# A change to a kernel

A Trainium2 kernel in raw Bass. Each change is traced through the code before it is run; then its result is given, and at the end why.

## The inputs

From the reference program:

~~~python
kernel_name = 'mk_xattn_ffn_d2_seqx_r8_64a6a6'
~~~

The reference program's inputs, by name, type and shape:

~~~text
x: float32 [4, 512, 128]
ctx_1024: float32 [4, 32, 128]
mask_BxS2_bf1: bool [4, 32]
L0_xattn_Wq: float32 [128, 128]
L0_xattn_bq: float32 [128]
L0_xattn_Wk: float32 [128, 128]
L0_xattn_bk: float32 [128]
L0_xattn_Wv: float32 [128, 128]
L0_xattn_bv: float32 [128]
L0_xattn_Wo: float32 [128, 128]
L0_xattn_bo: float32 [128]
L0_ffn_router_w: float32 [8, 128]
L0_ffn_w1: float32 [8, 128, 512]
L0_ffn_w2: float32 [8, 512, 128]
L1_xattn_Wq: float32 [128, 128]
L1_xattn_bq: float32 [128]
L1_xattn_Wk: float32 [128, 128]
L1_xattn_bk: float32 [128]
L1_xattn_Wv: float32 [128, 128]
L1_xattn_bv: float32 [128]
L1_xattn_Wo: float32 [128, 128]
L1_xattn_bo: float32 [128]
L1_ffn_router_w: float32 [128, 8]
L1_ffn_router_b: float32 [8]
L1_ffn_w1: float32 [8, 128, 1024]
L1_ffn_b1: float32 [8, 1024]
L1_ffn_w2: float32 [8, 512, 128]
L1_ffn_b2: float32 [8, 128]
~~~

## The kernel

This version passes the check below. Parts that the changes do not touch are left out, as marked.

~~~python
from contextlib import ExitStack
import numpy as np
import concourse.bass as bass
from concourse import mybir
from concourse.alu_op_type import AluOpType as ALU
ACT = mybir.ActivationFunctionType
F32 = mybir.dt.float32
F16 = mybir.dt.float16
BF16 = mybir.dt.bfloat16
I32 = mybir.dt.int32
U8 = mybir.dt.uint8
AX = mybir.AxisListType.X
P = 128
BATCH, SEQ, DIM = 4, 512, 128
KEYS, HEADS = 32, 16
# ... lines 16 to 22 stand in the diff
HID = 512
# ... lines 24 to 31 stand in the diff
TOPK = (2, 1)
CONSTS = 22
SLOT_TILES = tuple(k * TILES + EXPERTS - 1 for k in TOPK)
MAXT = max(SLOT_TILES)
MAXI = -(-MAXT // 4) * 4
DMA = 16
CREDIT = BLOCK
def ready(eng, sem, count):
    eng.wait_ge(sem, count + CREDIT)
def free(eng, sem, count):
    eng.wait_ge(sem, count + CREDIT)
def settle(eng, sem):
    eng.sem_inc(sem, 1)
def pipelined(eng, n, stages, block=BLOCK, head=None, tail=None):
    most = max(lag for lag, _ in stages)
    assert most <= block
    def steps(b, count):
        for s in range(count):
            for lag, emit in stages:
                item = b * block + (s - lag)
                if isinstance(item, int) and not 0 <= item < n:
                    continue
                emit(item, (s - lag) % block, b + (s - lag) // block)
            if head and isinstance(b, int) and b == 0:
                head(s)
            if tail and isinstance(b, int) and b * block + s >= n:
                tail(b * block + s - n)
    steps(0, block)
    full = n // block
    with eng.Fori(1, full) as b:
        steps(b, block)
    steps(full, n - full * block + most)
def positive(eng, sem, count):
    if count > 0:
        eng.wait_ge(sem, count)
def build(nc, a, out):
    ctx = ExitStack()
    with ctx:
        def sb(name, shape, dt=F32):
            return ctx.enter_context(nc.sbuf_tensor(name, shape, dt))
        def sem(name):
            return ctx.enter_context(nc.semaphore(name))
        def cols(t, i, w=P):
            return t[:, bass.ds(i * w, w)]
        xn_dram = nc.dram_tensor("xn_rows", [TOKENS, DIM], F32, kind="Internal").ap()
        xx_dram = nc.dram_tensor("xn_x_rows", [TOKENS, 2 * DIM], F32, kind="Internal").ap()
        y_dram = nc.dram_tensor("expert_rows", [2 * TOKENS, DIM], F32, kind="Internal").ap()
        out_rows = out.rearrange("b s d -> (b s) d")
        x = sb("x", [P, TILES * DIM])
# ... lines 81 to 86 stand in the diff
        iota_row = sb("iota_row", [P, P], F16)
        iota_tiles = sb("iota_tiles", [P, MAXT], F16)
        tile_no = sb("tile_no", [P, MAXT])
        prefer = sb("prefer", [P, EXPERTS])
        steps128 = sb("steps128", [P, TILES])
        token1 = sb("token1", [P, 2 * TILES])
        carry = sb("carry", [P, EXPERTS * TILES])
        ones8 = sb("ones8", [P, EXPERTS])
        eps = sb("eps", [P, 1])
        minus_half = sb("minus_half", [P, 1])
        minus_one = sb("minus_one", [P, 1])
        ctx_sb = sb("ctx_sb", [P, DIM])
        ctxT = sb("ctxT", [P, P])
# ... lines 100 to 106 stand in the diff
            wv.append(sb(f"wv{L}", [P, DIM]))
            wo.append(sb(f"wo{L}", [P, DIM]))
            kT.append(sb(f"kT{L}", [P, P]))
            bq.append(sb(f"bq{L}", [P, 1]))
            bk.append(sb(f"bk{L}", [P, 1]))
# ... lines 112 to 118 stand in the diff
        rw_in = sb("rw_in", [EXPERTS, DIM])
        rw = [sb("rw0", [P, EXPERTS]), sb("rw1", [P, EXPERTS])]
        rb = sb("rb", [P, EXPERTS])
        WC = (HID, 2 * HID + 2 * CH)
        w1 = [sb("w1_0", [P, EXPERTS * WC[0]]), sb("w1_1", [P, EXPERTS * WC[1]])]
        w_ring = sb("w_ring", [P, 2 * WC[1]])
        w2 = [sb("w2_0", [P, EXPERTS * HID]), sb("w2_1", [P, EXPERTS * HID])]
        b1_in = sb("b1_in", [EXPERTS * 2 * CH, P])
# ... lines 127 to 129 left out
        bst2 = sb("bst2", [P, GROUP * 6])
        mv2 = sb("mv2", [P, GROUP * 2])
        vareps, rstd, mr, nbias = (sb(n, [P, TILES]) for n in ("vareps", "rstd", "mr", "nbias"))
        vareps2, rstd2, mr2, nbias2 = (sb(n, [P, TILES]) for n in ("vareps2", "rstd2", "mr2", "nbias2"))
        xn = sb("xn", [P, 2 * GW])
        xT = sb("xT", [P, TOKENS])
        xb = sb("xb", [P, BLOCK * DIM])
        qT = sb("qT", [P, 2 * P])
        mx = sb("mx", [P, 2 * HEADS])
# ... lines 139 to 146 stand in the diff
        gexp = sb("gexp", [P, TILES])
        red = sb("red", [P, 8, TILES])
        tmp = sb("tmp", [P, TE])
        tmp2 = sb("tmp2", [P, TE])
# ... lines 151 to 172 left out
        idx_ring = sb("idx_ring", [P, 2 * BLOCK], I32)
        idx2_ring = sb("idx2_ring", [P, 2 * BLOCK], I32)
        rows = sb("rows", [P, BLOCK * 2 * DIM])
        slotsT = sb("slotsT", [P, 2 * P])
        sig, hidT = shifted, probsT
        xkeep = sb("xkeep", [P, BLOCK * DIM])
        yout = xb
        psA = ctx.enter_context(nc.psum_tensor("psA", [P, 4 * 512], F32))
        psB = ctx.enter_context(nc.psum_tensor("psB", [P, 2 * 512], F32))
        psX = ctx.enter_context(nc.psum_tensor("psX", [P, 512], F32))
        psL = ctx.enter_context(nc.psum_tensor("psL", [P, 512], F32))
        def b1_column(r, c):
            return w_ring[:, r * WC[1] + 2 * HID + c:r * WC[1] + 2 * HID + c + 1]
        def ps_scores(r):
# ... lines 187 to 194 stand in the diff
        setup_banks = [psA[:, k * 512:k * 512 + P] for k in range(4)] + [psB[:, 0:P], psB[:, 512:512 + P],
                                                                         psX[:, 0:P], psL[:, 0:P]]
        in_x0, in_x1, in_ctx, in_w0, in_w1, in_b0, in_small = map(sem, (
            "in_x0", "in_x1", "in_ctx", "in_w0", "in_w1", "in_b0", "in_small"))
        in_e0, in_e1, in_bias = map(sem, ("in_e0", "in_e1", "in_bias"))
        consts, zeroed = sem("consts"), sem("zeroed")
# ... lines 201 to 207 stand in the diff
        nb_ready, xT_ps, xT_ready = sem("nb_ready"), sem("xT_ps"), sem("xT_ready")
        xn_ready = [sem("xn_ready_act"), sem("xn_ready_dve")]
# ... lines 210 to 216 stand in the diff
        fnames = ["idx", "idx2", "keep", "w", "T_ps", "xT", "h_ps", "act", "hid", "y_ps", "y"]
        F = [{n: sem(f"f_{n}_{L}") for n in fnames} for L in range(2)]
        gathered = [[sem(f"gathered{L}_{u}") for u in range(BLOCK)] for L in range(2)]
        written = [[sem(f"written{L}_{u}") for u in range(BLOCK)] for L in range(2)]
        R = [{n: sem(f"r_{n}_{L}") for n in ("gap", "exp", "onehot", "prefix", "hots", "table", "index", "experts", "sindex")}
             for L in range(2)]
# ... lines 223 to 230 stand in the diff
            "gpsimd": (("idx", "idx2"), ("idx", "idx2")), "tensor": (("T_ps", "h_ps", "y_ps"),) * 2,
            "scalar": (("xT", "hid", "y"), ("xT", "act")), "vector": (("w",), ("w", "keep", "hid", "y")),
        }
        def give_credit(eng, name):
            for n in makers[name]:
                eng.sem_inc(A[n], CREDIT)
            for L in range(2):
                for n in expert_makers[name][L]:
                    eng.sem_inc(F[L][n], CREDIT)
        block = ctx.enter_context(nc.Block())
# ... lines 241 to 253 stand in the diff
            sp.dma_start(b1_in[:, :], a["L1_ffn_b1"].rearrange("e (c p) -> (e c) p", p=P)).then_inc(in_bias, 16)
            for L, s_in in ((0, in_e0), (1, in_e1)):
                n1 = HID * (L + 1)
                sp.dma_start(w1[L][:, :].rearrange("p (e n) -> p e n", n=WC[L])[:, :, 0:n1],
# ... lines 258 to 267 stand in the diff
                            sp.dma_start(ybuf[:, ((g % 2) * 2 + k) * GW:((g % 2) * 2 + k + 1) * GW]
                                         .rearrange("p (t d) -> p t d", d=DIM), y_rows[:, k, g]).then_inc(y_in[g % 2], 16)
                dst = xn_dram if L == 0 else xx_dram[:, 0:DIM]
# ... lines 271 to 281 stand in the diff
                    sp.wait_ge(written[L][u], 16 * (g + 1))
                    sp.sem_inc(landed, 1)
                pipelined(sp, SLOT_TILES[L], [(0, landed_rows)])
        @block.gpsimd
        def _(pool):
            give_credit(pool, "gpsimd")
            pool.memset(ident[:, :], 0.0).then_inc(zeroed, 1)
            pool.memset(headmask[:, :], 1.0).then_inc(zeroed, 1)
            pool.memset(groupmask[:, :], 1.0).then_inc(zeroed, 1)
# ... lines 291 to 293 left out
            pool.memset(onesb[:, :], 1.0).then_inc(consts, 1)
# ... lines 295 to 301 left out
            pool.affine_select(out=ident[:, :], in_=ident[:, :], compare_op=ALU.not_equal, fill=1.0, base=0,
                               pattern=[[-1, P]], channel_multiplier=1).then_inc(consts, 1)
            for m, n, w in ((headmask, HEADS, HD), (groupmask, HPC, KEYS)):
# ... lines 305 to 307 left out
            for m, n, w in ((headmask, HEADS, HD), (groupmask, HPC, KEYS)):
                pool.affine_select(out=m[:, :], in_=m[:, :], compare_op=ALU.is_ge, fill=0.0, base=w - 1,
                                   pattern=[[w, n]], channel_multiplier=-1).then_inc(consts, 1)
            pool.affine_select(out=before[:, :], in_=before[:, :], compare_op=ALU.is_gt, fill=0.0, base=0,
                               pattern=[[1, P]], channel_multiplier=-1).then_inc(consts, 1)
            pool.affine_select(out=carry[:, :], in_=carry[:, :], compare_op=ALU.not_equal, fill=0.0, base=0,
                               pattern=[[0, EXPERTS], [1, TILES]], channel_multiplier=0).then_inc(consts, 1)
# ... lines 315 to 321 stand in the diff
                for b in range(first, BATCH):
                    pool.tensor_tensor(kbd[L][:, b * HK:(b + 1) * HK].rearrange("p (h k) -> p h k", h=HEADS),
                                       kT[L][:, b * KEYS:(b + 1) * KEYS].unsqueeze(1).to_broadcast([P, HEADS, KEYS]),
                                       headmask[:, :].unsqueeze(2).to_broadcast([P, HEADS, KEYS]),
                                       ALU.mult).then_inc(kbd_ready[L], 1)
# ... lines 327 to 331 left out
            for L in range(2):
                D, N0 = A, L * TILES
                def norm_terms(g):
                    c = slice(g * GROUP, (g + 1) * GROUP)
                    m = mv[:, :].rearrange("p (t k) -> p k t", k=2)
                    pool.wait_ge(mv_ready, N0 + GROUP * (g + 1))
                    link(pool.tensor_tensor(vareps[:, c], m[:, 1, c], eps[:, :].to_broadcast([P, GROUP]), ALU.add))
                    link(pool.tensor_tensor(rstd[:, c], vareps[:, c], minus_half[:, :].to_broadcast([P, GROUP]), ALU.pow))
                    link(pool.tensor_tensor(mr[:, c], m[:, 0, c], rstd[:, c], ALU.mult))
                    pool.tensor_tensor(nbias[:, c], mr[:, c], minus_one[:, :].to_broadcast([P, GROUP]), ALU.mult
                                       ).then_inc(nb_ready, 1)
                def residual(i, u, g):
                    free(pool, D["x1"], N0 + i + 1 - BLOCK)
                    pool.tensor_tensor(xb[:, u * DIM:(u + 1) * DIM], cols(x, i), bo[L][:, :], ALU.add
                                       ).then_inc(D["xb"], 1)
                def norm_terms2(i, u, g):
                    if u != GROUP - 1:
                        return
                    G0 = L * GROUPS
                    c = bass.ds(g * GROUP, GROUP)
                    m = mv2[:, :].rearrange("p (t k) -> p k t", k=2)
                    ready(pool, D["mv2"], N0 + i + 1)
                    pool.tensor_tensor(vareps2[:, c], m[:, 1, :], eps[:, :].to_broadcast([P, GROUP]), ALU.add
                                       ).then_inc(D["veps2"], 1)
                    ready(pool, D["veps2"], G0 + g + 1)
                    pool.tensor_tensor(rstd2[:, c], vareps2[:, c], minus_half[:, :].to_broadcast([P, GROUP]), ALU.pow
                                       ).then_inc(D["rstd2"], 1)
                    ready(pool, D["rstd2"], G0 + g + 1)
                    pool.tensor_tensor(mr2[:, c], m[:, 0, :], rstd2[:, c], ALU.mult).then_inc(D["mr2"], 1)
                    ready(pool, D["mr2"], G0 + g + 1)
                    pool.tensor_tensor(nbias2[:, c], mr2[:, c], minus_one[:, :].to_broadcast([P, GROUP]), ALU.mult
# ... lines 363 to 366 left out
                for g in range(GROUPS):
                    norm_terms(g)
                pool.wait_ge(mv_ready, N0 + TILES)
                if L == 0:
                    pool.wait_ge(in_b0, 16 * 4)
                pipelined(pool, TILES, [(1, residual), (4, norm_terms2)])
                if L == 0:
# ... lines 374 to 376 left out
                    pool.tensor_scalar(maskrow[0:1, :].rearrange("p (b h k) -> p b h k", b=BATCH, h=HEADS),
                                       maskf[0:1, :].rearrange("p (b k) -> p b k", b=BATCH).unsqueeze(2)
                                       .to_broadcast([1, BATCH, HEADS, KEYS]),
                                       -1.0, -FILL, ALU.add, ALU.mult).then_inc(mrow_ready, 1)
                NT = SLOT_TILES[L]
# ... lines 382 to 384 left out
                if L == 1:
                    pool.wait_ge(stored_x, 16 * GROUPS)
                W = (L + 1) * DIM
                src = xn_dram if L == 0 else xx_dram
                def fetch(name, ring, table, j, u, g):
                    if u % 4 == 0:
                        pool.tensor_copy(ring[:, u:u + 4], table[:, bass.ds(j, 4)]).then_inc(F[L][name], 1)
                    return 2 * g + u // 4 + 1
                def gather(j, u, g):
# ... lines 394 to 400 left out
                    pool.indirect_dma_start(rows[:, v * W:(v + 1) * W], None, src,
                                            bass.IndirectOffsetOnAxis(ap=idx_ring[:, u:u + 1], axis=0)
                                            ).then_inc(gathered[L][v], 16)
                dst, rows_out = (y_dram, 2 * TOKENS) if L == 0 else (out_rows, TOKENS)
                last_row = pool.to_reg(rows_out - 1)
                def scatter(j, u, g):
                    v = u % BLOCK
                    if isinstance(j, int) and j == 0:
                        pool.wait_ge(R[L]["sindex"], 1)
                    ready(pool, F[L]["y"], j + 1)
                    fetched = fetch("idx2", idx2_ring, sidx[L], j, u, g)
                    ready(pool, F[L]["idx2"], fetched)
                    settle(pool, waited["gpsimd"])
                    pool.indirect_dma_start(dst, bass.IndirectOffsetOnAxis(ap=idx2_ring[:, u:u + 1], axis=0),
# ... lines 415 to 417 left out
                pipelined(pool, NT, [(0, gather), (6, scatter)], block=2 * BLOCK)
# ... lines 419 to 422 left out
        def _(act):
# ... lines 424 to 427 left out
            for L, s_in in ((0, in_b0), (1, in_small)):
                act.dma_start(bk[L][:, :], column(a[f"L{L}_xattn_bk"])).then_inc(s_in, 16)
                act.dma_start(bv[L][:, :], row(a[f"L{L}_xattn_bv"])).then_inc(s_in, 16)
                act.dma_start(bq[L][:, :], column(a[f"L{L}_xattn_bq"])).then_inc(s_in, 16)
                act.dma_start(bo[L][:, :], row(a[f"L{L}_xattn_bo"])).then_inc(s_in, 16)
# ... lines 433 to 437 left out
            for L in range(2):
                D, N0 = A, L * TILES
                def normalise(n, rs, nb):
                    def emit(g):
                        if n % 2 == 0:
                            act.wait_ge(nb_ready, L * GROUPS + g + 1)
                        else:
                            ready(act, D["nb2"], L * GROUPS + g + 1)
                        positive(act, xT_ps, GROUPS * n + g - 1)
                        if g >= 2 and n % 2:
                            act.wait_ge(stored[g % 2], 16 * (2 * L + g // 2))
                        for t in range(GROUP // 2):
                            i = g * GROUP + t
                            act.activation(xn[:, ((g % 2) * GROUP + t) * P:((g % 2) * GROUP + t + 1) * P],
                                           x[:, i * DIM:(i + 1) * DIM], ACT.Identity, bias=nb[:, i:i + 1],
                                           scale=rs[:, i:i + 1]).then_inc(xn_ready[0], 1)
                    return emit
                def evac_x(n):
                    def emit(g):
                        act.wait_ge(xT_ps, GROUPS * n + g + 1)
                        act.activation(xT[:, g * GW:(g + 1) * GW], ps_group[n % 2][g], ACT.Copy).then_inc(xT_ready, 1)
                    return emit
                def evac_q(i, u, g):
                    r = u % 2
                    ready(act, D["q_ps"], N0 + i + 1)
                    free(act, D["s_ps"], N0 + i - 1)
                    act.activation(qT[:, r * P:(r + 1) * P], ps_q, ACT.Identity, bias=bq[L][:, 0:1]).then_inc(D["qT"], 1)
                def exp(i, u, g):
                    r = u % 2
                    ready(act, D["sh"], N0 + i + 1)
                    free(act, D["pT_ps"], N0 + i - 1)
                    act.activation(probs[:, r * HK:(r + 1) * HK], shifted[:, r * HK:(r + 1) * HK], ACT.Exp,
                                   scale=SCALE).then_inc(D["p"], 1)
                def evac_p(i, u, g):
                    r = u % 2
                    ready(act, D["pT_ps"], N0 + i + 1)
# ... lines 474 to 484 stand in the diff
                norm1(1)
                def normalise_next(k):
                    if k + 1 < GROUPS:
                        evac1(k + 1)
                    if k + 2 < GROUPS:
                        norm1(k + 2)
                if L == 0:
                    act.wait_ge(in_b0, 16 * 4)
                norm, evac = normalise(2 * L + 1, rstd2, nbias2), evac_x(2 * L + 1)
                def normalise_rest(k):
# ... lines 495 to 502 stand in the diff
                    act.activation(gexp[:, :], tmp[:, 0:TILES], ACT.Exp).then_inc(R[L]["exp"], 1)
                NT = SLOT_TILES[L]
                E = F[L]
                def gelu(j, u, g):
                    r = u % 2
                    ready(act, E["h_ps"], j + 1)
                    free(act, E["y_ps"], j - 1)
                    act.activation(hidT[:, r * HID:(r + 1) * HID], psA[:, r * 512:r * 512 + HID], ACT.Gelu
                                   ).then_inc(E["hid"], 1)
                def sigmoid(j, u, g):
                    r = u % 2
                    ready(act, E["h_ps"], j + 1)
                    free(act, E["hid"], j - 1)
                    for c in range(CH):
                        last = act.activation(sig[:, r * HID + c * P:r * HID + (c + 1) * P],
                                              psA[:, (2 * r + 1) * 512 + c * P:(2 * r + 1) * 512 + (c + 1) * P],
                                              ACT.Sigmoid, bias=b1_column(r, CH + c))
                    last.then_inc(E["act"], 1)
                def evac_slots(j, u, g):
                    r = u % 2
                    ready(act, E["T_ps"], j + 1)
                    free(act, E["h_ps"], j - 1)
                    act.activation(slotsT[:, r * P:(r + 1) * P], ps_slots[r], ACT.Copy).then_inc(E["xT"], 1)
                def evac_y(j, u, g):
                    ready(act, E["y_ps"], j + 1)
                    free(act, landed, j + 1 - BLOCK)
                    act.activation(yout[:, u * DIM:(u + 1) * DIM], ps_rows[u % 2], ACT.Copy
                                   ).then_inc(E["y"], 1)
                if L == 0:
                    pipelined(act, NT, [(0, evac_slots), (1, gelu), (2, evac_y)])
                else:
                    pipelined(act, NT, [(0, evac_slots), (1, sigmoid)])
        @block.vector
        def _(dve):
# ... lines 537 to 549 left out
            def setup_keys_values(L):
                setup_evac(lambda ps: V.tensor_scalar(kT[L][:, :], ps, bk[L][:, 0:1], None, ALU.add))
                if L == 1:
                    dve.wait_ge(sb_set, evac[0])
                    dve.wait_ge(mask_ready, 1)
                    link(V.tensor_tensor(kT[1][:, :], kT[1][:, :], maskf[:, :], ALU.mult))
                    dve.sem_inc(kT_ready, 1)
                else:
                    dve.wait_ge(sb_set, evac[0])
                    dve.sem_inc(kT_ready, 1)
                    V.tensor_tensor(kbd[L][:, 0:HK].rearrange("p (h k) -> p h k", h=HEADS),
                                    kT[L][:, 0:KEYS].unsqueeze(1).to_broadcast([P, HEADS, KEYS]),
                                    headmask[:, :].unsqueeze(2).to_broadcast([P, HEADS, KEYS]),
                                    ALU.mult).then_inc(kbd_ready[L], 1)
# ... lines 564 to 578 stand in the diff
                    setup_evac(lambda ps: V.tensor_copy(t[1][:, :], ps))
                setup_keys_values(1)
                setup_evac(lambda ps: V.tensor_copy(
                    w1[1][:, :].rearrange("p (e n) -> p e n", n=WC[1])[:, :, 2 * HID:],
                    ps[:, 0:EXPERTS * 2 * CH].rearrange("p (e c) -> p e c", e=EXPERTS)))
                dve.wait_ge(sb_set, evac[0])
            def stats(L, g):
                tiles = range(g * GROUP, (g + 1) * GROUP)
                if L == 1:
                    dve.wait_ge(y_in[g % 2], 32 * (g // 2 + 1))
                    for k in range(2):
                        for t, i in enumerate(tiles):
                            xi = x[:, i * DIM:(i + 1) * DIM]
                            if k == 1:
                                dve.wait_ge(x_half, i + 1)
                            V.scalar_tensor_tensor(xi, ybuf[:, (((g % 2) * 2 + k) * GROUP + t) * DIM:
                                                            (((g % 2) * 2 + k) * GROUP + t + 1) * DIM],
                                                   gate[k][:, i:i + 1], xi, ALU.mult, ALU.add
# ... lines 597 to 603 stand in the diff
                for i in tiles:
                    V.bn_aggr(mv[:, 2 * i:2 * i + 2], bst[:, 6 * i:6 * i + 6]).then_inc(mv_ready, 1)
            def normalise_half(n, rs, nb):
                def emit(g):
                    L = n // 2
                    if n % 2 == 0:
                        dve.wait_ge(nb_ready, L * GROUPS + g + 1)
                    else:
                        ready(dve, A["nb2"], L * GROUPS + g + 1)
                    positive(dve, xT_ps, GROUPS * n + g - 1)
                    if g >= 2 and n % 2:
                        dve.wait_ge(stored[g % 2], 16 * (2 * L + g // 2))
                    for t in range(GROUP // 2, GROUP):
                        i = g * GROUP + t
                        V.tensor_scalar(xn[:, ((g % 2) * GROUP + t) * P:((g % 2) * GROUP + t + 1) * P],
                                        x[:, i * DIM:(i + 1) * DIM], rs[:, i:i + 1], nb[:, i:i + 1],
                                        ALU.mult, ALU.add).then_inc(xn_ready[1], 1)
# ... lines 621 to 623 left out
            V.tensor_copy(ctxrep[:, :].rearrange("p (b r k) -> p b r k", b=BATCH, r=HPC),
                          ctxT[:, :].rearrange("p (b k) -> p b k", b=BATCH).unsqueeze(2)
                          .to_broadcast([P, BATCH, HPC, KEYS])).then_inc(rep_ready, 1)
# ... lines 627 to 630 left out
            for L in range(2):
                D, N0 = A, L * TILES
# ... lines 633 to 638 left out
                def stats_next(k):
                    if k + 2 < GROUPS:
                        stats(L, k + 2)
                    if k + 1 < GROUPS:
                        half(k + 1)
                def shift(i, u, g):
                    r = u % 2
                    sc = ps_scores(r).rearrange("p (h k) -> p h k", h=HEADS)
                    ready(dve, D["s_ps"], N0 + i + 1)
                    V.tensor_reduce(mx[:, r * HEADS:(r + 1) * HEADS], sc, axis=AX, op=ALU.max).then_inc(D["mx"], 1)
                    ready(dve, D["mx"], N0 + i + 1)
                    free(dve, D["p"], N0 + i - 1)
                    V.tensor_tensor(shifted[:, r * HK:(r + 1) * HK].rearrange("p (h k) -> p h k", h=HEADS), sc,
                                    mx[:, r * HEADS:(r + 1) * HEADS].unsqueeze(2).to_broadcast([P, HEADS, KEYS]),
# ... lines 653 to 667 stand in the diff
                    V.tensor_tensor(cols(x, i), ps_y, xb[:, u * DIM:(u + 1) * DIM], ALU.add).then_inc(D["x1"], 1)
                    ready(dve, D["x1"], N0 + i + 1)
                    if u == 0:
                        free(dve, D["mr2"], L * GROUPS + g)
                    settle(dve, waited["vector"])
                    V.bn_stats(bst2[:, 6 * u:6 * u + 6], cols(x, i)).then_inc(D["stat2"], 1)
                    ready(dve, D["stat2"], N0 + i + 1)
                    settle(dve, waited["vector"])
                    V.bn_aggr(mv2[:, 2 * u:2 * u + 2], bst2[:, 6 * u:6 * u + 6]).then_inc(D["mv2"], 1)
                pipelined(dve, TILES, [(1, shift), (3, normalise), (4, add)],
                          head=stats_next, tail=normalise_half(2 * L + 1, rstd2, nbias2))
                K = TOPK[L]
                NT = SLOT_TILES[L]
# ... lines 681 to 684 left out
                def over_e(t):
                    return t.unsqueeze(2).to_broadcast([P, TILES, EXPERTS])
                SUM, RM = red[:, 0, :], red[:, 1, :]
                dve.wait_ge(logit, N0 + TILES)
                if L == 0:
                    link(V.tensor_copy(lg[:, :], psL[:, 0:TE]))
                else:
                    link(V.tensor_tensor(te(lg[:, :]), te(psL[:, 0:TE]),
                                         rb[:, :].unsqueeze(1).to_broadcast([P, TILES, EXPERTS]), ALU.add))
                tops = [red[:, 4, :], red[:, 5, :]]
                for k in range(K):
                    link(V.tensor_reduce(tops[k], te(lg[:, :]), axis=AX, op=ALU.max))
                    link(V.tensor_tensor(te(tmp[:, :]), te(lg[:, :]), over_e(tops[k]), ALU.is_equal))
                    link(V.tensor_tensor(te(tmp2[:, :]), te(tmp[:, :]),
                                         prefer[:, :].unsqueeze(1).to_broadcast([P, TILES, EXPERTS]), ALU.mult))
                    link(V.tensor_reduce(RM, te(tmp2[:, :]), axis=AX, op=ALU.max))
                    link(V.tensor_tensor(te(oh[k][:, :]), te(tmp2[:, :]), over_e(RM), ALU.is_equal))
                    if k + 1 < K:
                        link(V.scalar_tensor_tensor(lg[:, :], oh[k][:, :], -3e38, lg[:, :], ALU.mult, ALU.add))
# ... lines 704 to 708 left out
                if K == 2:
                    V.tensor_tensor(tmp[:, 0:TILES], tops[1], tops[0], ALU.subtract).then_inc(R[L]["gap"], 1)
                    dve.wait_ge(R[L]["exp"], 1)
                    link(V.tensor_scalar(SUM, gexp[:, :], 1.0, None, ALU.add))
                    link(V.reciprocal(gate[0][:, :], SUM))
                    link(V.tensor_tensor(gate[1][:, :], gexp[:, :], gate[0][:, :], ALU.mult))
                dve.wait_ge(R[L]["prefix"], 1)
                link(V.tensor_copy(et(tot[:, :]), psL[:, 256:256 + TE].rearrange("p (t e) -> p e t", e=EXPERTS)))
                link(V.tensor_tensor_scan(incl[:, :], carry[:, :], tot[:, :], 0.0, ALU.mult, ALU.add))
                count = et(incl[:, :])[:, :, TILES - 1]
                link(V.tensor_tensor(et(cmp[:, :]), count.unsqueeze(2).to_broadcast([P, EXPERTS, TILES]),
                                     steps128[:, :].unsqueeze(1).to_broadcast([P, EXPERTS, TILES]), ALU.is_gt))
                ntile, upto, base = (etile[:, k, :] for k in range(3))
                link(V.tensor_reduce(ntile, et(cmp[:, :]), axis=AX, op=ALU.add))
                link(V.tensor_tensor_scan(upto, ones8[:, :], ntile, 0.0, ALU.mult, ALU.add))
                link(V.tensor_tensor(base, upto, ntile, ALU.subtract))
                link(V.tensor_tensor(tot[:, :], incl[:, :], tot[:, :], ALU.subtract))
                link(V.scalar_tensor_tensor(et(incl[:, :]), base.unsqueeze(2).to_broadcast([P, EXPERTS, TILES]),
                                            float(P), et(tot[:, :]), ALU.mult, ALU.add))
                link(V.tensor_tensor(te(slotmat[:, :]), te(psL[:, 128:128 + TE]),
                                     incl[:, :].rearrange("p (e t) -> p t e", t=TILES), ALU.add))
                for k in range(K):
                    link(V.tensor_tensor(tmp[:, :], slotmat[:, :], oh[k][:, :], ALU.mult))
# ... lines 732 to 764 left out
                def copy_weights(j, u, g):
# ... lines 766 to 774 left out
                    if L == 1:
# ... lines 776 to 778 left out
                        V.tensor_tensor(xkeep[:, u * DIM:(u + 1) * DIM], rows[:, (2 * u + 1) * DIM:(2 * u + 2) * DIM],
                                        b2[:, bass.ds(e * DIM, DIM)], ALU.add).then_inc(E["keep"], 1)
                def glu(j, u, g):
# ... lines 782 to 784 left out
                    for c in range(CH):
                        w = slice(r * HID + c * P, r * HID + (c + 1) * P)
                        last = V.scalar_tensor_tensor(hidT[:, w], psA[:, 2 * r * 512 + c * P:2 * r * 512 + (c + 1) * P],
                                                      b1_column(r, c), sig[:, w], ALU.add, ALU.mult)
                    last.then_inc(E["hid"], 1)
                def residual(j, u, g):
                    ready(dve, E["y_ps"], j + 1)
                    ready(dve, E["keep"], j + 1)
                    free(dve, landed, SLOT_TILES[0] + j + 1 - BLOCK)
# ... lines 794 to 796 left out
                if L == 0:
                    pipelined(dve, NT, [(0, copy_weights)])
                else:
                    dve.wait_ge(in_bias, 32)
                    pipelined(dve, NT, [(0, copy_weights), (1, glu), (2, residual)])
        @block.tensor
        def _(pe):
            give_credit(pe, "tensor")
            T = nc.tensor
# ... lines 806 to 812 left out
            def setup_keys_values(L):
                setup(lambda d: T.matmul(d, wk[L][:, :], ctxT[:, :], start=True, stop=True))
                for b in range(BATCH):
                    setup(lambda d: T.matmul(d, ctxrep[:, b * P:(b + 1) * P], wv[L][:, :], start=True, stop=True))
            def setup_layer1():
                ready(pe, F[0]["y"], SLOT_TILES[0])
                for k in range(4):
                    setup(lambda d: T.transpose(d, wload[:, k * DIM:(k + 1) * DIM], ident[:, :]))
# ... lines 821 to 823 left out
                setup(lambda d: T.transpose(d[:, 0:EXPERTS * 2 * CH], b1_in[:, :],
                                            ident[0:EXPERTS * 2 * CH, 0:EXPERTS * 2 * CH]))
# ... lines 826 to 828 left out
            setup(lambda d: T.transpose(d, ctx_sb[:, :], ident[:, :]))
# ... lines 830 to 834 left out
            setup(lambda d: T.transpose(d[:, 0:EXPERTS], rw_in[:, :], ident[0:EXPERTS, 0:EXPERTS]))
            pe.wait_ge(sb_set, done[0])
            for L in range(2):
                D, N0 = A, L * TILES
                def transpose_x(n):
                    def emit(g):
                        before_it = g - 1 if n % 2 else g
                        positive(pe, xT_ready, GROUPS * n + before_it)
                        for t in range(GROUP):
                            pe.wait_ge(xn_ready[t // 2], (TILES * n + GROUP * g) // 2 + t % 2 + 1)
                            last = T.transpose(ps_group[n % 2][g][:, t * P:(t + 1) * P],
                                               xn[:, ((g % 2) * GROUP + t) * P:((g % 2) * GROUP + t + 1) * P],
                                               ident[:, :])
                        last.then_inc(xT_ps, 1)
                    return emit
                def logits(g):
                    pe.wait_ge(xT_ready, GROUPS * (2 * L + 1) + g + 1)
                    for i in range(g * GROUP, (g + 1) * GROUP):
                        T.matmul(psL[:, i * EXPERTS:(i + 1) * EXPERTS], xT[:, i * P:(i + 1) * P], rw[L][:, :],
                                 start=True, stop=True).then_inc(logit, 1)
                def queries(i, u, g):
                    free(pe, D["qT"], N0 + i)
                    T.matmul(ps_q, wq[L][:, :], cols(xT, i), start=True, stop=True).then_inc(D["q_ps"], 1)
                def scores(i, u, g):
# ... lines 859 to 867 stand in the diff
                    ready(pe, D["p"], N0 + i + 1)
                    free(pe, D["pT"], N0 + i - 1)
                    for c in range(CH):
                        last = T.transpose(ps_probsT(r)[:, c * P:(c + 1) * P],
                                           probs[:, r * HK + c * P:r * HK + (c + 1) * P], ident[:, :])
                    last.then_inc(D["pT_ps"], 1)
                def values(i, u, g):
# ... lines 875 to 893 stand in the diff
                first = transpose_x(2 * L)
# ... lines 895 to 901 stand in the diff
                def transpose_next(k):
                    if k + 1 < GROUPS:
                        first(k + 1)
                    else:
                        pe.wait_ge(xT_ready, GROUPS * (2 * L + 1))
                def transpose_rest(k):
                    if k == 1:
                        ready(pe, D["sh"], N0 + TILES)
                    if k >= 1:
# ... lines 911 to 917 stand in the diff
                NT = SLOT_TILES[L]
                pe.wait_ge(R[L]["onehot"], 1)
                T.matmul(psL[:, 128:128 + TE], before[:, :], oh16[:, :], start=True, stop=True)
                T.matmul(psL[:, 256:256 + TE], ones16[:, :], oh16[:, :], start=True, stop=True
                         ).then_inc(R[L]["prefix"], 1)
                KT = TOPK[L] * TILES
                for q in range(KT):
                    pe.wait_ge(R[L]["hots"], q + 1)
                    last = T.matmul(psL[:, 384:384 + NT], rowhot[:, q * P:(q + 1) * P],
                                    colhot[:, q * NT:(q + 1) * NT], start=q == 0, stop=q == KT - 1)
                last.then_inc(R[L]["table"], 1)
# ... lines 929 to 932 left out
                def transpose_rows(j, u, g):
                    r = u % 2
                    pe.wait_ge(gathered[L][u], 16 * (g + 1))
                    free(pe, E["xT"], j - 1)
                    T.transpose(ps_slots[r], rows[:, u * W:u * W + DIM], ident[:, :]).then_inc(E["T_ps"], 1)
                def up(j, u, g):
                    r = u % 2
                    ready(pe, E["xT"], j + 1)
                    ready(pe, E["w"], j + 1)
                    free(pe, E["hid"], j - 1)
                    for c in range((L + 1) * CH):
                        at = ((L + 1) * r + c // CH) * 512 + c % CH * P
                        last = T.matmul(psA[:, at:at + P], w_ring[:, r * WC[1] + c * P:r * WC[1] + (c + 1) * P],
                                        slotsT[:, r * P:(r + 1) * P], start=True, stop=True)
                    last.then_inc(E["h_ps"], 1)
                def down(j, u, g):
                    r = u % 2
                    e = pe.value_load(etab[L][0:1, bass.ds(j, 1)], min_val=0, max_val=EXPERTS - 1)
                    ready(pe, E["hid"], j + 1)
                    free(pe, E["y"], j - 1)
                    for c in range(CH):
                        last = T.matmul(ps_rows[r], hidT[:, r * HID + c * P:r * HID + (c + 1) * P],
                                        w2[L][:, bass.ds(e * HID + c * DIM, DIM)], start=c == 0, stop=c == CH - 1)
                    last.then_inc(E["y_ps"], 1)
                pipelined(pe, NT, [(0, transpose_rows), (1, up), (2, down)])
_INS = ['x', 'ctx_1024', 'mask_BxS2_bf1'] + [
    f'L{L}_xattn_{n}' for L in range(2) for n in ('Wq', 'bq', 'Wk', 'bk', 'Wv', 'bv', 'Wo', 'bo')] + [
    'L0_ffn_router_w', 'L0_ffn_w1', 'L0_ffn_w2', 'L1_ffn_router_w', 'L1_ffn_router_b',
    'L1_ffn_w1', 'L1_ffn_b1', 'L1_ffn_w2', 'L1_ffn_b2']
def kernel(**inputs):
# ... lines 963 to 972 left out
    out = nc.dram_tensor("out", (BATCH, SEQ, DIM), F32, kind="ExternalOutput").ap()
# ... lines 974 to 976 left out
~~~

## The check

Each version is built for the chip and then run in the instruction-level simulator with its race detector on. The run must end, and the outputs must be finite and agree with the reference within bounds. A version can fail by a data race, a semaphore race, a deadlock, NaN or inf, wrong values, a read of memory that it has not written, or a refusal by the build. The simulator fills memory that was never written with NaN and refuses most reads of bytes that still belong to an earlier tile.

## Change 1, to the kernel above

~~~diff
--- before.py
+++ after.py
@@ -16,7 +16,7 @@
 HD = DIM // HEADS
 TOKENS = BATCH * SEQ
 TILES = TOKENS // P
-GROUP = SEQ // P
+GROUP = BATCH
 GROUPS = TILES // GROUP
 GW = GROUP * P
 EXPERTS = 8
@@ -24,8 +24,8 @@
 CH = HID // P
 HK = HEADS * KEYS
 HPC = P // KEYS
-VW = HPC * (HD + 1)
-BLOCK = 4
+CD = HPC * HD
+BLOCK = BATCH
 EPS = 1e-5
 SCALE = float(HD) ** -0.5
 FILL = -1e8 / SCALE
@@ -81,6 +81,7 @@
         ident = sb("ident", [P, P])
         headmask = sb("headmask", [P, HEADS])
         groupmask = sb("groupmask", [P, HPC])
+        ones_bd = sb("ones_bd", [P, CD])
         before = sb("before", [P, P], F16)
         ones16 = sb("ones16", [P, P], F16)
         onesb = sb("onesb", [P, P], BF16)
@@ -100,7 +101,7 @@
         ybuf = sb("ybuf", [P, 2 * 2 * GW])
         wload, ctxrep, vrows = (ybuf[:, k * GW:(k + 1) * GW] for k in range(3))
         wq, wk, wv, wo, kT = [], [], [], [], []
-        bq, bk, bv, bo, kbd, vaug = [], [], [], [], [], []
+        bq, bk, bv, bo, kbd, vbd = [], [], [], [], [], []
         for L in range(2):
             wq.append(sb(f"wq{L}", [P, DIM]))
             wk.append(sb(f"wk{L}", [P, DIM]))
@@ -112,7 +113,7 @@
             bv.append(sb(f"bv{L}", [P, DIM]))
             bo.append(sb(f"bo{L}", [P, DIM]))
             kbd.append(sb(f"kbd{L}", [P, BATCH * HK]))
-            vaug.append(sb(f"vaug{L}", [P, BATCH * CH * VW]))
+            vbd.append(sb(f"vbd{L}", [P, BATCH * DIM]))
         mask8 = sb("mask8", [P, P], U8)
         maskf = sb("maskf", [P, P])
         maskrow = sb("maskrow", [1, BATCH * HK], BF16)
@@ -139,8 +140,7 @@
         shifted = sb("shifted", [P, 2 * HK])
         probs = sb("probs", [P, 2 * HK])
         probsT = sb("probsT", [P, 2 * HK])
-        rsum = sb("rsum", [P, 2 * HEADS])
-        heads_out = sb("heads_out", [P, 2 * DIM])
+        rsum = sb("rsum", [P, 2 * P])
         headsT = sb("headsT", [P, 2 * P])
         TE = TILES * EXPERTS
         lg = sb("lg", [P, TE])
@@ -187,8 +187,7 @@
             return psA[:, r * 512:r * 512 + HK]
         def ps_probsT(r):
             return psA[:, (2 + r) * 512:(2 + r) * 512 + HK]
-        ps_out = psB[:, 0:CH * VW]
-        ps_oT, ps_y = psB[:, 512:512 + P], psB[:, 512 + P:512 + P + DIM]
+        ps_out, ps_sums, ps_y = psB[:, 0:P], psB[:, P:2 * P], psB[:, 512:512 + DIM]
         ps_slots, ps_rows = [psX[:, 0:P], psL[:, 0:P]], [psB[:, 0:DIM], psB[:, 512:512 + DIM]]
         ps_q = psX[:, 0:P]
         ps_group = [[psA[:, 0:512]] + [psL[:, :]] * (GROUPS - 1), [psA[:, 0:512], psA[:, 512:2 * 512]] * 2]
@@ -201,7 +200,7 @@
         ps_set, sb_set = sem("ps_set"), sem("sb_set")
         kT_ready, rep_ready = sem("kT_ready"), sem("rep_ready")
         mask_ready, kbd_ready = sem("mask_ready"), [sem("kbd0_ready"), sem("kbd1_ready")]
-        vaug_ready = [sem("vaug0_ready"), sem("vaug1_ready")]
+        vbd_ready = [sem("vbd0_ready"), sem("vbd1_ready")]
         mrow_ready = sem("mrow_ready")
         vchain = sem("vchain")
         stat, mv_ready, pchain = sem("stat"), sem("mv_ready"), sem("pchain")
@@ -210,7 +209,7 @@
         logit, x_mixed, x_half = sem("logit"), sem("x_mixed"), sem("x_half")
         y_in = [sem("y_in0"), sem("y_in1")]
         stored, stored_x = [sem("stored0"), sem("stored1")], sem("stored_x")
-        names = ["q_ps", "qT", "s_ps", "mx", "sh", "p", "pT_ps", "pT", "o_ps", "rs", "o", "oT_ps", "oT", "y_ps",
+        names = ["q_ps", "qT", "s_ps", "mx", "sh", "p", "pT_ps", "pT", "o_ps", "rs", "o", "y_ps",
                  "x1", "xb", "stat2", "mv2", "veps2", "rstd2", "mr2", "nb2"]
         A = {n: sem(n) for n in names}
         landed = sem("landed")
@@ -223,8 +222,8 @@
         waited = {n: sem(f"waited_{n}") for n in ("gpsimd", "vector")}
         makers = {
             "gpsimd": ("xb", "veps2", "rstd2", "mr2", "nb2"),
-            "scalar": ("qT", "p", "pT", "oT"),
-            "tensor": ("q_ps", "s_ps", "pT_ps", "o_ps", "oT_ps", "y_ps"),
+            "scalar": ("qT", "p", "pT"),
+            "tensor": ("q_ps", "s_ps", "pT_ps", "o_ps", "y_ps"),
             "vector": ("mx", "sh", "rs", "o", "x1", "stat2", "mv2"),
         }
         expert_makers = {
@@ -241,13 +240,14 @@
         @block.sync
         def _(sp):
             sp.sem_inc(landed, CREDIT)
-            xr = a["x"].rearrange("b (t p) d -> p (b t) d", p=P)
+            xr = a["x"].rearrange("b (g p) d -> p g b d", p=P)
             xv = x[:, :].rearrange("p (t d) -> p t d", d=DIM)
             sp.dma_start(ctx_sb[:, :], a["ctx_1024"].rearrange("b s d -> (b s) d")).then_inc(in_ctx, 16)
-            sp.dma_start(xv[:, 0:GROUP, :], xr[:, 0:GROUP, :]).then_inc(in_x0, 16)
+            sp.dma_start(xv[:, 0:GROUP, :], xr[:, 0]).then_inc(in_x0, 16)
             for t, n in ((wk, "Wk"), (wv, "Wv"), (wq, "Wq"), (wo, "Wo")):
                 sp.dma_start(t[0][:, :], a[f"L0_xattn_{n}"]).then_inc(in_w0, 16)
-            sp.dma_start(xv[:, GROUP:, :], xr[:, GROUP:, :]).then_inc(in_x1, 16)
+            for g in range(1, GROUPS):
+                sp.dma_start(xv[:, g * GROUP:(g + 1) * GROUP, :], xr[:, g]).then_inc(in_x1, 16)
             for k, n in enumerate(("Wq", "Wk", "Wv", "Wo")):
                 sp.dma_start(wload[:, k * DIM:(k + 1) * DIM], a[f"L1_xattn_{n}"]).then_inc(in_w1, 16)
             sp.dma_start(rw_in[:, :], a["L0_ffn_router_w"]).then_inc(in_w1, 16)
@@ -258,10 +258,10 @@
                              a[f"L{L}_ffn_w1"].rearrange("e c n -> c e n")).then_inc(s_in, 16)
                 sp.dma_start(w2[L][:, :].rearrange("p (k d) -> p k d", d=DIM),
                              a[f"L{L}_ffn_w2"].rearrange("e (c p) d -> p (e c) d", p=P)).then_inc(s_in, 16)
-            y_rows = y_dram.rearrange("(k g t p) d -> p k g t d", p=P, t=GROUP, g=GROUPS)
+            y_rows = y_dram.rearrange("(k b g p) d -> p k g b d", p=P, b=BATCH, g=GROUPS)
             for L in range(2):
                 if L == 1:
-                    sp.wait_ge(vaug_ready[1], 2 * BATCH)
+                    sp.wait_ge(vbd_ready[1], BATCH)
                     for g in range(GROUPS):
                         positive(sp, x_mixed, GROUP * (g - 1))
                         for k in range(2):
@@ -271,11 +271,11 @@
                 for g in range(GROUPS):
                     if L == 1:
                         ready(sp, A["x1"], TILES + GROUP * (g + 1))
-                        sp.dma_start(xx_dram[g * GW:(g + 1) * GW, DIM:].rearrange("(t p) d -> p t d", p=P),
+                        sp.dma_start(xx_dram[:, DIM:].rearrange("(b g p) d -> p g b d", p=P, g=GROUPS)[:, g],
                                      xv[:, g * GROUP:(g + 1) * GROUP, :]).then_inc(stored_x, 16)
                     for h in range(2):
                         sp.wait_ge(xn_ready[h], (TILES * (2 * L + 1) + GROUP * (g + 1)) // 2)
-                    sp.dma_start(dst[g * GW:(g + 1) * GW, :].rearrange("(t p) d -> p t d", p=P),
+                    sp.dma_start(dst.rearrange("(b g p) d -> p g b d", p=P, g=GROUPS)[:, g],
                                  xn[:, (g % 2) * GW:(g % 2 + 1) * GW].rearrange("p (t d) -> p t d", d=DIM)
                                  ).then_inc(stored[g % 2], 16)
                 def landed_rows(j, u, g):
@@ -315,7 +315,8 @@
             for t, pat, base, cm in (
                     (iota_row, [[1, P]], 0, 0), (iota_tiles, [[1, MAXT]], 0, 0), (tile_no, [[1, MAXT]], 0, 0),
                     (prefer, [[-1, EXPERTS]], EXPERTS, 0), (steps128, [[P, TILES]], 0, 0),
-                    (token1[:, 0:TILES], [[P, TILES]], 1, 1), (token1[:, TILES:], [[-P, TILES]], -1, -1)):
+                    (token1[:, 0:TILES], [[P, GROUPS], [SEQ, BATCH]], 1, 1),
+                    (token1[:, TILES:], [[-P, GROUPS], [-SEQ, BATCH]], -1, -1)):
                 pool.iota(t[:, :], pat, base=base, channel_multiplier=cm,
                           allow_small_or_imprecise_dtypes=True).then_inc(consts, 1)
             def spread_keys(L, first):
@@ -474,11 +475,6 @@
                     free(act, D["o_ps"], N0 + i - 1)
                     act.activation(probsT[:, r * HK:(r + 1) * HK], ps_probsT(r), ACT.Copy
                                    ).then_inc(D["pT"], 1)
-                def evac_o(i, u, g):
-                    r = u % 2
-                    ready(act, D["oT_ps"], N0 + i + 1)
-                    free(act, D["y_ps"], N0 + i - 1)
-                    act.activation(headsT[:, r * P:(r + 1) * P], ps_oT, ACT.Copy).then_inc(D["oT"], 1)
                 norm1, evac1 = normalise(2 * L, rstd, nbias), evac_x(2 * L)
                 norm1(0)
                 evac1(0)
@@ -495,8 +491,10 @@
                     norm(k)
                     if k:
                         evac(k - 1)
-                pipelined(act, TILES, [(4, evac_o), (0, evac_q), (1, exp), (2, evac_p)],
+                pipelined(act, TILES, [(0, evac_q), (1, exp), (2, evac_p)],
                           head=normalise_next, tail=normalise_rest)
+                for k in range(2, GROUPS):
+                    normalise_rest(k)
                 evac(GROUPS - 1)
                 if L == 0:
                     act.wait_ge(R[L]["gap"], 1)
@@ -564,15 +562,15 @@
                 for b in range(BATCH):
                     setup_evac(lambda ps: V.tensor_tensor(vrows[:, b * DIM:(b + 1) * DIM], ps, bv[L][:, :], ALU.add))
                 dve.wait_ge(sb_set, evac[0])
-                va = vaug[L][:, :].rearrange("p (b h d) -> p b h d", b=BATCH, h=HEADS)
+                if L == 0:
+                    V.tensor_copy(ones_bd[:, :].rearrange("p (h d) -> p h d", h=HPC),
+                                  groupmask[:, :].unsqueeze(2).to_broadcast([P, HPC, HD])).then_inc(vbd_ready[L], 1)
                 for b in range(BATCH):
-                    vc = va[:, b].rearrange("p (c h) d -> p c h d", c=CH)
-                    vr = vrows[:, b * DIM:(b + 1) * DIM].rearrange("p (c h d) -> p c h d", c=CH, h=HPC)
-                    V.tensor_tensor(vc[:, :, :, 0:HD], vr,
+                    v = slice(b * DIM, (b + 1) * DIM)
+                    V.tensor_tensor(vbd[L][:, v].rearrange("p (c h d) -> p c h d", c=CH, h=HPC),
+                                    vrows[:, v].rearrange("p (c h d) -> p c h d", c=CH, h=HPC),
                                     groupmask[:, :].unsqueeze(1).unsqueeze(3).to_broadcast([P, CH, HPC, HD]),
-                                    ALU.mult).then_inc(vaug_ready[L], 1)
-                    V.tensor_copy(vc[:, :, :, HD], groupmask[:, :].unsqueeze(1).to_broadcast([P, CH, HPC])
-                                  ).then_inc(vaug_ready[L], 1)
+                                    ALU.mult).then_inc(vbd_ready[L], 1)
             def setup_layer1():
                 dve.wait_ge(in_small, 16 * 7)
                 for k, t in enumerate((wq, wk, wv, wo)):
@@ -597,7 +595,7 @@
                                                    ).then_inc((x_half, x_mixed)[k], 1)
                     dve.wait_ge(x_mixed, (g + 1) * GROUP)
                 else:
-                    dve.wait_ge(in_x0 if g == 0 else in_x1, 16)
+                    dve.wait_ge(in_x0 if g == 0 else in_x1, 16 * max(g, 1))
                 for i in tiles:
                     V.bn_stats(bst[:, 6 * i:6 * i + 6], x[:, i * DIM:(i + 1) * DIM]).then_inc(stat, 1)
                 dve.wait_ge(stat, L * TILES + (g + 1) * GROUP)
@@ -653,15 +651,12 @@
                                     ALU.subtract).then_inc(D["sh"], 1)
                 def normalise(i, u, g):
                     r = u % 2
-                    po = ps_out.rearrange("p (h d) -> p h d", h=HEADS)
                     ready(dve, D["o_ps"], N0 + i + 1)
-                    V.reciprocal(rsum[:, r * HEADS:(r + 1) * HEADS], po[:, :, HD]).then_inc(D["rs"], 1)
+                    free(dve, D["y_ps"], N0 + i - 1)
+                    V.reciprocal(rsum[:, r * P:(r + 1) * P], ps_sums).then_inc(D["rs"], 1)
                     ready(dve, D["rs"], N0 + i + 1)
-                    free(dve, D["oT_ps"], N0 + i - 1)
-                    V.tensor_tensor(heads_out[:, r * DIM:(r + 1) * DIM].rearrange("p (h d) -> p h d", h=HEADS),
-                                    po[:, :, 0:HD],
-                                    rsum[:, r * HEADS:(r + 1) * HEADS].unsqueeze(2).to_broadcast([P, HEADS, HD]),
-                                    ALU.mult).then_inc(D["o"], 1)
+                    V.tensor_tensor(headsT[:, r * P:(r + 1) * P], ps_out, rsum[:, r * P:(r + 1) * P], ALU.mult
+                                    ).then_inc(D["o"], 1)
                 def add(i, u, g):
                     ready(dve, D["y_ps"], N0 + i + 1)
                     ready(dve, D["xb"], N0 + i + 1)
@@ -859,9 +854,9 @@
                     r = u % 2
                     ready(pe, D["qT"], N0 + i + 1)
                     free(pe, D["sh"], N0 + i - 1)
-                    last = T.matmul(ps_scores(r), qT[:, r * P:(r + 1) * P], cols(kbd[L], g, HK), start=True, stop=L == 0)
+                    last = T.matmul(ps_scores(r), qT[:, r * P:(r + 1) * P], kbd[L][:, u * HK:(u + 1) * HK], start=True, stop=L == 0)
                     if L == 1:
-                        last = T.matmul(ps_scores(r), onesb[0:1, :], cols(maskrow, g, HK), start=False, stop=True)
+                        last = T.matmul(ps_scores(r), onesb[0:1, :], maskrow[:, u * HK:(u + 1) * HK], start=False, stop=True)
                     last.then_inc(D["s_ps"], 1)
                 def transpose_p(i, u, g):
                     r = u % 2
@@ -875,19 +870,16 @@
                     r = u % 2
                     ready(pe, D["pT"], N0 + i + 1)
                     free(pe, D["o"], N0 + i)
-                    for c in range(CH):
-                        last = T.matmul(ps_out[:, c * VW:(c + 1) * VW],
-                                        probsT[:, r * HK + c * P:r * HK + (c + 1) * P],
-                                        vaug[L][:, bass.ds(g * CH * VW + c * VW, VW)], start=True, stop=True)
+                    for k in range(2):
+                        for c in range(CH):
+                            weights = ones_bd[:, :] if k else vbd[L][:, u * DIM + c * CD:u * DIM + (c + 1) * CD]
+                            last = T.matmul((ps_out, ps_sums)[k][c * CD:(c + 1) * CD, :], weights,
+                                            probsT[:, r * HK + c * P:r * HK + (c + 1) * P], start=True, stop=True)
                     last.then_inc(D["o_ps"], 1)
-                def transpose_o(i, u, g):
+                def project(i, u, g):
                     r = u % 2
                     ready(pe, D["o"], N0 + i + 1)
                     free(pe, D["x1"], N0 + i)
-                    T.transpose(ps_oT, heads_out[:, r * DIM:(r + 1) * DIM], ident[:, :]).then_inc(D["oT_ps"], 1)
-                def project(i, u, g):
-                    r = u % 2
-                    ready(pe, D["oT"], N0 + i + 1)
                     T.matmul(ps_y, headsT[:, r * P:(r + 1) * P], wo[L][:, :], start=True, stop=True).then_inc(D["y_ps"], 1)
                 if L == 1:
                     setup_layer1()
@@ -895,7 +887,7 @@
                 first(0)
                 pe.wait_ge(xT_ready, GROUPS * 2 * L + 1)
                 pe.wait_ge(kbd_ready[L], BATCH)
-                pe.wait_ge(vaug_ready[L], 2 * BATCH)
+                pe.wait_ge(vbd_ready[L], BATCH + 1 - L)
                 if L == 1:
                     pe.wait_ge(mrow_ready, 1)
                 transpose = transpose_x(2 * L + 1)
@@ -911,7 +903,7 @@
                         transpose(k - 1)
                     if k >= 2:
                         logits(k - 2)
-                pipelined(pe, TILES, [(1, scores), (4, transpose_o), (3, values), (0, queries), (2, transpose_p),
+                pipelined(pe, TILES, [(1, scores), (3, values), (0, queries), (2, transpose_p),
                                       (4, project)], head=transpose_next, tail=transpose_rest)
                 transpose_rest(GROUPS)
                 logits(GROUPS - 1)
~~~

### Trace

1. The hunks in order.
   - GROUP becomes BATCH (4), BLOCK becomes BATCH (4), and VW is replaced by CD = HPC*HD = 4*8 = 32.
   - `ones_bd` is added. `vaug` becomes `vbd`, `rsum` grows to [P, 256], and `heads_out` goes.
   - `ps_out` and `ps_sums` share psB bank 0, and `ps_y` sits in psB bank 1. Semaphores `oT_ps` and `oT` go.
   - The x load is regrouped: one DMA for g=0 on `in_x0`, three DMAs on `in_x1`. The y, xx and xn DRAM views are reordered.
   - `token1` gets new iota patterns.
   - ACT loses `evac_o`, and its tail is extended by hand.
   - `vbd` setup replaces `vaug` setup. `stats` waits on `in_x1` with `16 * max(g, 1)`.
   - `normalise`, `scores`, `values` and `project` are rewritten, and `transpose_o` goes.

2. Tile order. Is every index consistent with i = 4g + b? `xr[:, g]` is [p, b, d] and fills x tiles 4g..4g+3, one per batch. Token number is b*512 + g*128 + p. The iota pattern `[[P, GROUPS], [SEQ, BATCH]]`, base 1, channel 1, gives p + 128g + 512b + 1: column 0 is p+1, column 6 (g=1, b=2) is p+1153, column 15 is p+1921. The DRAM views `(b g p) d` and `(k b g p) d` put the same rows there. `scores` picks `kbd` and `maskrow` by u, the batch, since u is i modulo 4. The order agrees everywhere.

3. Space. Per partition in bytes, `rsum` adds 1024-128 = 896, `heads_out` frees 1024, `ones_bd` adds 128, and each `vbd` is 2048 against 2304. The total falls by 512.

4. First reads of the new constants. `ones_bd` is written by DVE in layer 0 and increments `vbd_ready[0]`; four `vbd` writes follow, giving 5. PE waits `BATCH + 1 - L` = 5, then 4 for layer 1. SP waits `vbd_ready[1]` >= 4 before loading `ybuf`, which is every reader of `vrows`. Each of these waits takes the whole count, so nothing is read early.

5. `values` arithmetic and legality. Chunk c of `probsT` holds heads 4c..4c+3 by 32 keys. Weights [128, 32] give output partitions 32c..32c+31, starts 0, 32, 64, 96, which the Trainium skill's TensorE page lists as legal column tiles. Columns 0:128 hold the heads and 128:256 the sums. Does the second `start=True` in a bank and quadrant spoil the first result? The PSUM page says it clears bits, not data, and nothing accumulates here afterwards. The sums are each head's total repeated over 8 rows, so the division is right. The result is already features by tokens, the stationary form `project` needs.

6. PSUM and slot reuse. `values(i)` waits `o` for tile i-1, so the DVE reads of bank 0 are finished. `project(i)` waits `o` for i and `x1` for i-1, which frees bank 1. `headsT` slot i%2 is rewritten after `free(dve, D["y_ps"], N0 + i - 1)`, meaning `project(i-2)` has finished. That also implies `o` of i-2, so `rsum` is free. For i=5, tile 3 is projected before slot 1 is overwritten. DVE takes one PSUM input with one SBUF input in the multiply.

7. Can the shorter chain deadlock? At PE step s, `values(s-3)` needs `pT` from ACT step s-1 and `o(s-4)` from DVE step s-1; `project(s-4)` needs that same `o` and `x1(s-5)`. DVE step s needs `s_ps(s-1)`, `o_ps(s-3)` and `y_ps(s-4)`, all from PE step s. At s=6 this is tiles 5, 3 and 2, with no cycle.

8. ACT tail. The largest lag is now 2, so the last `steps(4, 2)` calls `normalise_rest(0)` and `(1)`, and the added loop calls 2 and 3. `normalise_rest(1)` ends on `evac(0)`, which waits for PE's `transpose(0)` at PE step 17. That needs `norm(0)` and DVE's half, both issued at step 16, and `sh` for tile 15. `evac_p(15)` precedes it in the ACT queue, so PE's remaining `values(15)` is fed. `norm(3)` needs tile 15's sum from PE step 19, where `project(15)` precedes the tail's `logits(1)`; that in turn needs `evac(1)` from `normalise_rest(2)`. Progress holds.

9. The x load. SP issues `sp.dma_start(xv[:, g * GROUP:(g + 1) * GROUP, :], xr[:, g]).then_inc(in_x1, 16)` for g = 1, 2, 3 in a row, with no wait between them. DVE reads under `dve.wait_ge(in_x0 if g == 0 else in_x1, 16 * max(g, 1))`, so 16, 32 and 48. Does `in_x1 >= 16` mean that tiles 4..7 have landed? Each DMA spreads over up to 16 engines, each adding 1. The Trainium skill's DMA page states that two in-flight DMAs sharing a semaphore can fill each other's count and that completion is not FIFO per issuing engine. For example, twelve increments of g=1 plus four of g=2 meet 16 while part of tiles 4..7 is missing.

10. Does another line order these DMAs? `stats(0, 1)` waits for this semaphore before `V.bn_stats(bst[:, 6 * i:6 * i + 6], x[:, i * DIM:(i + 1) * DIM])`. The printed SP code waits for nothing between the three, and the DVE waits cannot hold SP back. Only 48 at g=3 is the complete count. Before the change one DMA fed `in_x1`, so 16 was its full count.

11. Do comparable DMA streams in this kernel depend on partial counts? `y_in[g % 2]` receives group g+2 only after `positive(sp, x_mixed, GROUP * (g - 1))`, 4 at g=2, so group 0 was consumed first. At g=2 and g=3, `stored[g % 2]` takes its next DMA only after `xn_ready` from normalisations that waited for the prior store. `stored_x` is waited in full at 64. `in_x1` has neither guard.

12. Weighing. Attention arithmetic, tile order, slots and tail all close. The `in_x1` waits for 16 and 32 are partial counts of three DMAs, likely a structural ambiguity. An early read of x would be its consequence, but the wait itself would be the ambiguous object. The forecast is a semaphore race.

Verdict before the run: it fails with a semaphore race (chance of passing: 8 in 100).

### Result

The version passed the check.

## Why change 1 passed

A near version deadlocked:

~~~text
DeadlockException: Deadlock detected!
simulate(): machine quiescent with 43 timeline(s) still parked — deadlock:
  core 0 I-1230: parked on SemWait { wait: SyncWait { sync_type: semaphore, id: 127, ant_name: Some("xT_ps"), wait_mode: sem_ge_imm, wait_value: Some(8), wait_reg: None }, receive_overhead_ns: 8 }
  core 0 I-1938: parked on SemWait { wait: SyncWait { sync_type: semaphore, id: 131, ant_name: Some("logit"), wait_mode: sem_ge_imm, wait_value: Some(16), wait_reg: None }, receive_overhead_ns: 7 }
[cut]
~~~

From that version to this one:

~~~diff
--- before.py
+++ after.py
@@ -494,4 +494,6 @@
                 pipelined(act, TILES, [(0, evac_q), (1, exp), (2, evac_p)],
                           head=normalise_next, tail=normalise_rest)
+                for k in range(2, GROUPS):
+                    normalise_rest(k)
                 evac(GROUPS - 1)
                 if L == 0:
~~~

The easiest place to break was the ACT tail. With `evac_o` gone, ACT's largest lag is 2, so `steps(full, n - full * block + most)` runs two steps and calls `normalise_rest(0)` and `normalise_rest(1)`. The old lag of 4 supplied all four calls. The added loop makes the calls for 2 and 3, ahead of `evac(GROUPS - 1)`.

The near version lacks that loop. ACT goes straight to `evac(3)`, which in layer 0 waits for `xT_ps` at GROUPS*1 + 3 + 1 = 8, the value on which I-1230 is parked. By the code, `xn_ready[0]` then stands at 8 + 4 = 12, since `norm(2)` never ran, while PE's `transpose(2)` needs 13. `xT_ps` therefore stops at 6. PE never gets past it to `logits(1)`, so DVE's `dve.wait_ge(logit, N0 + TILES)` stays short of 16, matching I-1938. PE's place is likely, because the message is cut.

The deciding rule comes from the code: the number of tail calls is the largest lag, and every group needs its call. The attention rewrite holds because `values` waits for the previous `o`, `project` for the previous `x1`, and `normalise` for the `y_ps` of two tiles earlier.

The trace in hindsight. Steps 9, 10 and 12 decided the forecast. They took `dve.wait_ge(in_x0 if g == 0 else in_x1, 16 * max(g, 1))` with three DMAs that have no wait between them, and applied the Trainium skill's DMA page. That DMAs were still outstanding when DVE reached these waits was assumed. The printed code shows only that all three are issued by SP in program order, with waits at 16, 32 and 48. The run shows that the checker did not report these waits in this kernel.

The passing version still has this construction. The skill page says two in-flight DMAs sharing a semaphore can meet the count before the first has landed, and reports stale reads on trn2. The simulator run did not report these waits in this kernel; no chip run is shown. Before the change, `in_x1` had one DMA and 16 was its full count.

Step 8 reached the real risk and closed it correctly. Step 7 holds too: within DVE step s, `add` is the stage that needs `y_ps(s-4)`, while `normalise` needs only `y_ps(s-5)`.

To carry over. When a change removes the stage with the largest lag from a software pipeline, recount the tail calls that depended on it. Keep a DMA-count hazard stated by a skill page as a chip risk, unless another line orders those DMAs before the wait.
